# A change to a kernel

A Trainium2 kernel in raw Bass. Each change is traced through the code before it is run; then its result is given, and at the end why.

## The inputs

From the reference program:

~~~python
kernel_name = 'mk_adj_ffn_d1_adj_r2_e88384'
_drawn_inputs = setup_inputs
def setup_inputs(seed: int=0):
    np.random.seed(seed)
    _w = jnp.asarray
    def _rec_inputs():
        import jax
        import jax.numpy as jnp
        _gk = jax.random.key(seed)
        x = -0.0005146 + 1 * jax.random.normal(jax.random.fold_in(_gk, 1), (8, 1024, 128), jnp.float32)
        _a = jax.random.bernoulli(jax.random.fold_in(_gk, 2), 0.015625, (8, 1024, 1024))
        adj = _a.astype(jnp.int32)
        return (x, adj)
    x, adj = _rec_inputs()
    def _L0_gnn_setup():
        import jax, jax.numpy as jnp
        import numpy as np
        B, N, C, OUT, S = (4, 1024, 128, 128, 25)
        DENSITY = 0.008
        key = jax.random.key(seed)
        kA, kX, kW = jax.random.split(key, 3)
        A = jax.random.bernoulli(kA, DENSITY, (B, N, N)).astype(jnp.int32)
        X = jax.random.normal(kX, (B, N, C), dtype=jnp.float32)
        W = jax.random.normal(kW, (2 * C, OUT), dtype=jnp.float32) * np.float32(1.0 / np.sqrt(2 * C))
        b = jnp.zeros((OUT,), dtype=jnp.float32)
        return {'A': A, 'X': X, 'W': W, 'b': b}
    _L0_gnn_all = _L0_gnn_setup()
    _L0_gnn_in = {k: v for k, v in _L0_gnn_all.items() if k in ('W', 'b')}
    del _L0_gnn_all
    def _L0_ffn_setup():
        import jax, jax.numpy as jnp
        import numpy as np
        B, S, H, F, E, K = (8, 2048, 128, 256, 16, 2)
        EPS = 1e-05
        key = jax.random.key(seed)
        ks = jax.random.split(key, 9)
        sc = 0.02
        return {'x': jax.random.normal(ks[0], (B, S, H), dtype=jnp.float32), 'gate_w': jax.random.normal(ks[1], (H, E), dtype=jnp.float32) * sc, 'gate_b': jnp.zeros((E,), dtype=jnp.float32), 'w1': jax.random.normal(ks[2], (E, H, F), dtype=jnp.float32) * sc, 'b1': jnp.zeros((E, F), dtype=jnp.float32), 'w2': jax.random.normal(ks[3], (E, F, H), dtype=jnp.float32) * sc, 'b2': jnp.zeros((E, H), dtype=jnp.float32), 'gamma': jnp.ones((H,), dtype=jnp.float32), 'beta': jnp.zeros((H,), dtype=jnp.float32)}
    _L0_ffn_all = _L0_ffn_setup()
    _L0_ffn_in = {k: v for k, v in _L0_ffn_all.items() if k in ('gate_w', 'gate_b', 'w1', 'b1', 'w2', 'b2', 'gamma', 'beta')}
    del _L0_ffn_all
    return {'x': x, 'adj': adj, 'L0_gnn_W': _L0_gnn_in['W'], 'L0_gnn_b': _L0_gnn_in['b'], 'L0_ffn_gate_w': _L0_ffn_in['gate_w'], 'L0_ffn_gate_b': _L0_ffn_in['gate_b'], 'L0_ffn_w1': _L0_ffn_in['w1'], 'L0_ffn_b1': _L0_ffn_in['b1'], 'L0_ffn_w2': _L0_ffn_in['w2'], 'L0_ffn_b2': _L0_ffn_in['b2'], 'L0_ffn_gamma': _L0_ffn_in['gamma'], 'L0_ffn_beta': _L0_ffn_in['beta']}
def setup_inputs(seed=0):
    import zlib
    import numpy as np
    out = dict(_drawn_inputs(seed))
    spreads = {'L0_gnn_b': (0.0, 0.1),
     'L0_ffn_gate_b': (0.0, 0.27),
     'L0_ffn_b1': (0.0, 0.8),
     'L0_ffn_b2': (0.0, 0.286),
     'L0_ffn_gamma': (1.0, 0.2),
     'L0_ffn_beta': (0.0, 0.1)}
    factors = {'L0_ffn_w1': 3.987, 'L0_ffn_w2': 3.149}
    for name, (base, spread) in spreads.items():
        noise = np.random.default_rng([zlib.crc32(name.encode()), seed]).standard_normal(out[name].shape)
        drawn = base * np.exp(spread * noise) if base else spread * noise
        out[name] = jnp.asarray(drawn.astype(out[name].dtype))
    for name, factor in factors.items():
        out[name] = (out[name] * factor).astype(out[name].dtype)
    return out
~~~

## The kernel

This version passes the check below. Parts that the changes do not touch are left out, as marked.

~~~python
from contextlib import ExitStack
import numpy as np
import concourse.bass as bass
from concourse import mybir
F32 = mybir.dt.float32
F16 = mybir.dt.float16
I32 = mybir.dt.int32
U32 = mybir.dt.uint32
ALU = mybir.AluOpType
ACT = mybir.ActivationFunctionType
AX = mybir.AxisListType
P = 128
B, N, C = 8, 1024, 128
S = 25
E, F = 16, 256
FC = F // P
TILES = B * N // P
GT = 4
GROUPS = TILES // GT
GN = GT * P
BT = N // P
# ... lines 22 to 28 left out
R, L = 5, 5
# ... lines 30 to 35 left out
UNITS = PERIODS * PU
# ... lines 37 to 41 left out
def shape_constants():
# ... lines 43 to 49 left out
    return {"small": first, "priority": np.ascontiguousarray(priority),
            "counting": counting.astype(np.float16)}
HALVES = 2
TR = HALVES * P
QUEUE = B * N + TR
MOE_TILES = 2 * B * N // TR + E
ROW_TILES = E * QUEUE // TR + 1
# ... lines 57 to 69 stand in the diff
    order = [("all", 0)]
    for b in range(1, RUNS):
        order += [("all", b), ("run", b - 1)]
    order += [("run", RUNS - 1), ("degree", 0)]
# ... lines 74 to 80 left out
for _kind, _b, _ in ITEMS:
    BEHIND[_kind, _b] = {"all": _b, "run": _b + 1, "degree": RUNS + 1, "rest": RUNS + 4 + _b,
                         "rest_count": 2 * RUNS + 4}[_kind]
assert max(BEHIND.values()) <= UNITS - PU
def build(nc, x, adj, adj_t, W, b, gate_w, gate_b, w1, b1, w2, b2, gamma, beta, small, priority, counting,
          moe_small, gate_consts, out):
    with ExitStack() as ctx:
        def sb(name, shape, dt=F32):
            return ctx.enter_context(nc.sbuf_tensor(name, shape, dt))
        const = sb("const", [P, 2 * P])
        eps = sb("eps", [P, 1])
        x_sb = sb("x_sb", [P, TILES, C])
        mean_sb = sb("mean_sb", [P, TILES, 2])
# ... lines 94 to 104 stand in the diff
        m_all = sb("m_all", [P, TILES, C])
        w1_sb = sb("w1_sb", [P, E, F])
        w2_sb = sb("w2_sb", [P, E, FC * C])
        b1_sb = sb("b1_sb", [P, E, F])
        b2_sb = sb("b2_sb", [P, E, C])
        expert_loads = (
            (w1_sb[:], w1.rearrange("e p f -> p e f")),
            (b1_sb[:].rearrange("p e f -> p (e f)"), b1.rearrange("e f -> (e f)").partition_broadcast(P)),
            (w2_sb[:].rearrange("p e (k c) -> p e k c", k=FC), w2.rearrange("e (k p) c -> p e k c", p=P)),
# ... lines 114 to 122 stand in the diff
        def sb(name, shape, dt=F32):
            return ctx.enter_context(nc.sbuf_tensor(name, shape, dt))
        def ps(name, shape):
            return ctx.enter_context(nc.psum_tensor(name, shape, F32))
        def sem(name):
            return ctx.enter_context(nc.semaphore(name))
# ... lines 129 to 146 left out
        over = sb("over", [P, 2, GN], F16)
# ... lines 148 to 161 left out
        x_in = sem("x_in")
        adj_in = sem("adj_in")
        pool_ready = sem("pool_ready")
# ... lines 165 to 190 left out
        block = ctx.enter_context(nc.Block())
        @block.sync
        def _(sp):
            sp.dma_start(adj_sb[:], adj_g[0]).then_inc(adj_in, 16)
            sp.dma_start(cnt[:], counting).then_inc(cnt_in, 16)
            sp.dma_start(const[:], small).then_inc(small_in, 16)
            for k in range(4):
                tiles = slice(k * TILES // 4, (k + 1) * TILES // 4)
                sp.dma_start(x_sb[:, tiles, :], x_t[:, tiles, :]).then_inc(x_in, 16)
            with sp.Fori(0, GROUPS - 1) as q:
                sp.wait_ge(edge_ready, q + 1)
                sp.dma_start(adj_sb[:], adj_g[q + 1]).then_inc(adj_in, 16)
        @block.gpsimd
        def _(pool):
            g = nc.gpsimd
            g.memset(eps[:], EPS).then_inc(pool_ready, 1)
            g.memset(beyond_s[:], -float(S)).then_inc(pool_ready, 1)
            g.memset(beyond_l[:], -float(L)).then_inc(pool_ready, 1)
            g.memset(ones_f[:], 1.0).then_inc(pool_ready, 1)
            def sums(q, src, ready, summed):
                dst = run_sum
                pool.wait_ge(ready, q + 1)
                for b in range(2, RUNS + 1):
                    if b > 2:
                        pool.wait_ge(summed, q * (RUNS - 1) + (b - 2))
                    before = src[:, 0, :] if b == 2 else dst[:, b - 3, :]
                    g.tensor_tensor(dst[:, b - 2, :], before, src[:, b - 1, :], ALU.add).then_inc(summed, 1)
            def low_part(gr):
                pool.wait_ge(next_ready, gr + 1)
                g.tensor_tensor(lo_next[:], n_next[:], hi_next[:], ALU.subtract).then_inc(lo_ready, 1)
# ... lines 221 to 280 left out
        def _(pe):
# ... lines 282 to 287 left out
            def unit(q, gr, h, u):
# ... lines 289 to 293 left out
                before = max(k + UNITS if k < u else k for k in same if k != u)
# ... lines 295 to 318 left out
        def _(act):
# ... lines 320 to 338 left out
            def parts(gr):
                if not isinstance(gr, int):
                    act.wait_ge(parts_ready, 2 * gr)
                for t in range(BT):
                    col = bass.ds(gr * BT + t, 1)
# ... lines 344 to 372 left out
        def _(dve):
# ... lines 374 to 481 left out
            dve.wait_ge(item_read, GROUPS * NI)
            v.tensor_tensor(zero_flag[:], zero_flag[:], rest_flag[:], ALU.add).then_inc(flag_steps, 1)
            dve.wait_ge(flag_steps, 1)
            v.reduce_max(flags[:, 0:1], zero_flag[:], AX.X).then_inc(flag_steps, 1)
            dve.wait_ge(flags_summed, 1)
            v.tensor_scalar(flag[:], rank_ps[0][:, 0:1], 0.5, None, ALU.is_gt)
def general_maxima(nc, adj, priority, const, x_sb, mean_sb, rstd, agg_T, flag):
    with ExitStack() as ctx:
        def sb(name, shape, dt=F32):
            return ctx.enter_context(nc.sbuf_tensor(name, shape, dt))
        def sem(name):
            return ctx.enter_context(nc.semaphore(name))
        ident = const[:, 0:P]
# ... lines 495 to 507 left out
        got = sb("got", [P, S, C])
# ... lines 509 to 519 left out
        begun = sem("gen_begun")
# ... lines 521 to 524 left out
        block = ctx.enter_context(nc.Block())
        @block.sync
        def _(sp):
            wanted = sp.value_load(flag[0:1, 0:1], min_val=0, max_val=1)
            with sp.If(wanted > 0):
                sp.dma_start(pri[:], priority).then_inc(pri_in, 16)
                sp.wait_ge(zero_made, 1)
                sp.dma_start(table[:, N, :], zrow[:]).then_inc(table_out, 16)
                with sp.Fori(0, B) as g:
                    for t in range(BT):
                        sp.wait_ge(n_made, g * BT + (t + 1))
                        sp.dma_start(table_b[g, t], n_tile[:]).then_inc(n_stored, 16)
                sp.wait_ge(n_stored, 16 * (TILES + 1))
                sp.wait_ge(table_out, 16)
                sp.sem_inc(table_out, 1)
                sp.dma_start(adj_tile[:], adj_tiles[0]).then_inc(tile_in, 16)
                with sp.Fori(0, TILES - 1) as t:
                    sp.wait_ge(tile_done, t + 1)
                    sp.dma_start(adj_tile[:], adj_tiles[t + 1]).then_inc(tile_in, 16)
        @block.gpsimd
        def _(pool):
            wanted = pool.value_load(flag[0:1, 0:1], min_val=0, max_val=1)
            with pool.If(wanted > 0):
                pool.memset(zrow[:], 0.0).then_inc(zero_made, 1)
                pool.wait_ge(table_out, 17)
                with pool.Fori(0, TILES) as t:
                    pool.wait_ge(nbr_ready, t + 1)
                    pool.sem_inc(begun, 1)
                    for k in range(S):
                        pool.indirect_dma_start(
                            out=got[:, k, :], out_offset=None, in_=table_rows,
                            in_offset=bass.IndirectOffsetOnAxis(ap=nbr[:, k:k + 1], axis=0),
                        ).then_inc(gathered, 16)
        @block.tensor
        def _(pe):
            wanted = pe.value_load(flag[0:1, 0:1], min_val=0, max_val=1)
            with pe.If(wanted > 0):
                with pe.Fori(0, TILES) as t:
                    pe.wait_ge(tile_ready, t + 1)
                    nc.tensor.transpose(turned[:], tile_agg[:], ident).then_inc(tile_turned, 1)
        @block.vector
        def _(dve):
            v = nc.vector
            wanted = dve.value_load(flag[0:1, 0:1], min_val=0, max_val=1)
            with dve.If(wanted > 0):
                dve.sem_inc(n_stored, 16)
                with dve.Fori(0, TILES) as t:
                    tile = bass.ds(t, 1)
                    dve.wait_ge(n_stored, t * 16 + 16)
                    v.tensor_scalar(n_tile[:], x_sb[:, tile, :].rearrange("p a c -> p (a c)"),
                                    mean_sb[:, tile, 0], rstd[:, tile], ALU.subtract,
                                    ALU.mult).then_inc(n_made, 1)
                dve.wait_ge(pri_in, 16)
                with dve.Fori(0, TILES) as t:
                    steps = [0]
                    def after(instruction):
                        steps[0] += 1
                        instruction.then_inc(rank_steps, 1)
                        dve.wait_ge(rank_steps, steps[0])
# ... lines 584 to 591 left out
                    v.tensor_scalar(nbr[:], top[:, 0:S], -1.0, none_row[:, bass.ds(t, 1)],
                                    ALU.mult, ALU.add).then_inc(nbr_ready, 1)
                    after(v.tensor_scalar(floor[:], top[:, S:S + 1], 0.5, LOWEST, ALU.is_gt, ALU.mult))
                    dve.wait_ge(gathered, t * (16 * S) + 16 * S)
                    after(v.tensor_reduce(most[:], got[:].rearrange("p k c -> p c k"), AX.X, ALU.max))
                    after(v.tensor_scalar(most[:], most[:], floor[:], None, ALU.max))
                    v.tensor_scalar(tile_agg[:], most[:], SCALE, None, ALU.mult).then_inc(tile_ready, 1)
                    dve.wait_ge(tile_turned, t + 1)
# ... lines 600 to 606 stand in the diff
        def ps(name, shape, dt=F32):
            return ctx.enter_context(nc.psum_tensor(name, shape, dt))
        def sem(name):
            return ctx.enter_context(nc.semaphore(name))
        ident = const[:, 0:P]
# ... lines 612 to 614 left out
        ones = sb("ones", [1, P])
        gw_sb = sb("gw_sb", [P, E])
        grid = sb("grid", [P, GRID_COLS])
# ... lines 618 to 625 stand in the diff
        st = sb("st", [P, GT, 6])
        mv = sb("mv", [P, 2, GT, 2])
# ... lines 628 to 633 left out
        pick = sb("pick", [P, GT, TOP], U32)
        pickf = sb("pickf", [P, 2, GT])
# ... lines 636 to 644 stand in the diff
        place = sb("place", [P, GT, E])
        picked = sb("picked", [P, 2, GT, E])
# ... lines 647 to 658 stand in the diff
        logit_ps = [ps(f"logit_ps{k}", [P, GT, E]) for k in range(2)]
        place_ps = [ps(f"place_ps{k}", [P, GT, E]) for k in range(2)]
        consts_in = sem("consts_in")
        pool_ready = sem("tok_pool_ready")
        spare_out = sem("spare_out")
# ... lines 664 to 681 left out
        sent_ready = sem("sent_ready")
# ... lines 683 to 686 left out
        slot_ready = sem("slot_ready")
        begun = sem("scatters_begun")
# ... lines 689 to 691 left out
        tails_out = sem("tails_out")
        list_steps = sem("list_steps")
# ... lines 694 to 704 stand in the diff
                (W_sb[:], W.rearrange("(k p) o -> p k o", p=P)),
                (rows[:, 0:C], b.rearrange("(a c) -> a c", a=1)),
                (rows[:, C:C + E], gate_b.rearrange("(a c) -> a c", a=1)),
                (gw_sb[:], gate_w),
                (grid[:], moe_small),
# ... lines 710 to 718 stand in the diff
            sp.wait_ge(weights_in, 16 * len(expert_loads))
            clear_tails(sp, 0)
# ... lines 721 to 729 stand in the diff
                step(GROUPS // 2, j)
        def exists(it, k, lag):
            if not isinstance(it, int):
                return True
            return 0 <= 2 * it + k - lag < GROUPS
        def place_of(it, k, lag):
            return it * 2 + (k - lag), (k - lag) % 2, it + (k - lag) // 2
        @block.gpsimd
# ... lines 738 to 744 stand in the diff
                i, h, _ = place_of(it, k, 6)
                pool.wait_ge(sent_ready, i + 1)
                pool.wait_ge(slot_ready, i + 1)
                pool.sem_inc(begun, 1)
                for c in range(2):
# ... lines 750 to 756 stand in the diff
            for h in range(2):
                pool.wait_ge(scattered[h], 16 * 2 * GT * (GROUPS // 2))
        @block.vector
        def _(dve):
            v = nc.vector
            def stage_n(it, k):
# ... lines 763 to 765 left out
                for a in range(GT):
                    col = bass.ds(i * GT + a, 1)
# ... lines 768 to 770 left out
            def stage_x1(it, k):
                i, h, _ = place_of(it, k, 2)
                tiles = bass.ds(i * GT, GT)
                dve.sem_clear(x1_steps)
                dve.wait_ge(lin_ready, i + 1)
                v.scalar_tensor_tensor(x_sb[:, tiles, :], lin[h][:], 0.0, x_sb[:, tiles, :], ALU.max,
                                       ALU.add).then_inc(x1_steps, 1)
# ... lines 778 to 798 left out
            def stage_top(it, k):
# ... lines 800 to 808 left out
                v.tensor_tensor(gap[:, bass.ds(i * GT, GT)], top2[:, h, :, 1], top2[:, h, :, 0],
                                ALU.subtract).then_inc(gap_ready, 1)
# ... lines 811 to 815 left out
            def stage_pick(it, k):
# ... lines 817 to 826 left out
                v.tensor_tensor(both[:, h, :, :], chosen[:, bass.ds(i * (2 * GT), GT), :],
                                chosen[:, bass.ds(i * (2 * GT) + GT, GT), :], ALU.add).then_inc(both_ready, 1)
                dve.wait_ge(both_ready, i + 1)
                dve.wait_ge(run_ready, i + 1)
                with nc.allow_low_precision(reason="counts up to 128 are exact"):
                    v.tensor_reduce(group_sum[:], both[:, h, :, :].rearrange("p a e -> p e a"), AX.X,
                                    ALU.add).then_inc(pick_steps, 1)
                dve.wait_ge(pick_steps, 7)
                v.tensor_tensor(run[:, bass.ds(i + 1, 1), :], run[:, bass.ds(i, 1), :],
                                group_sum[:].unsqueeze(1), ALU.add).then_inc(run_ready, 1)
            def stage_place(it, k):
                i, h, half = place_of(it, k, 6)
                these = bass.ds(i * (2 * GT), 2 * GT)
# ... lines 840 to 843 left out
                v.tensor_tensor(place[:], place_ps[h][:], queue_start, ALU.add).then_inc(place_steps, 1)
                dve.wait_ge(place_steps, 1)
                v.tensor_tensor(picked[:].rearrange("p c a e -> p c (a e)"),
                                chosen[:, these, :].rearrange("p (c a) e -> p c (a e)", c=2),
# ... lines 848 to 857 stand in the diff
                if exists(it, k, 6):
                    stage_place(it, k)
                if exists(it, k, 4):
                    stage_top(it, k)
                if exists(it, k, 0):
                    stage_n(it, k)
                if exists(it, k, 4):
                    stage_pick(it, k)
                if exists(it, k, 2):
                    stage_m(it, k)
            v.memset(run[:, 0, :], 0.0).then_inc(run_ready, 1)
            v.memset(row["ones"][:], 1.0).then_inc(list_steps, 1)
# ... lines 870 to 874 left out
            def after(instruction):
                nonlocal n
                n += 1
                instruction.then_inc(list_steps, 1)
                dve.wait_ge(list_steps, n)
            dve.wait_ge(list_steps, 2)
            n = 2
            v.tensor_tensor(tail[:], count[0:1, :], queue_start[0:1, 0, :], ALU.add).then_inc(tail_ready, 1)
            after(v.tensor_scalar(row_int[:], count[:], float(TR - 1), None, ALU.add))
            after(v.tensor_scalar(row_int[:], row_int[:], TR.bit_length() - 1, None, ALU.arith_shift_right))
            after(v.tensor_copy(row["tiles"][:], row_int[:]))
            after(v.tensor_tensor_scan(row["upto"][:], row["ones"][:], row["tiles"][:], 0.0, ALU.mult, ALU.add))
# ... lines 887 to 889 left out
            after(v.tensor_reduce(line["expert"][:], past[:], AX.X, ALU.add))
            after(v.tensor_tensor(past[:], past[:], row["tiles"][0:1, :].unsqueeze(1).to_broadcast(wide), ALU.mult))
            after(v.tensor_reduce(line["before"][:], past[:], AX.X, ALU.add))
            after(v.tensor_tensor(line["index"][:], number, line["before"][:], ALU.subtract))
            after(v.tensor_scalar(line["row"][:], line["expert"][:], float(QUEUE // TR), None, ALU.mult))
# ... lines 895 to 907 stand in the diff
            after(v.tensor_tensor(weight_all[:, 1, :], eg[:], weight_all[:, 0, :], ALU.mult))
        @block.scalar
        def _(act):
            s = nc.scalar
            def step(it, k):
                if exists(it, k, 1):
# ... lines 914 to 919 left out
                    s.copy(nT[:, h, :, :], turned[:]).then_inc(nT_ready, 1)
                if exists(it, k, 3):
# ... lines 922 to 925 left out
                    s.copy(mT[:, h, :, :], m_turned_ps[:]).then_inc(mT_ready, 1)
                if exists(it, k, 2):
                    i, h, _ = place_of(it, k, 2)
                    act.wait_ge(x1_stats, i + 1)
                    s.activation(sd[:, h, :], mv[:, h, :, 1], ACT.Sqrt, bias=eps[:]).then_inc(x1_std, 1)
                if exists(it, k, 3):
                    i, h, _ = place_of(it, k, 3)
                    act.wait_ge(m_ready, i + 1)
                    s.copy(m_all[:, bass.ds(i * GT, GT), :], m[:, h, :, :]).then_inc(m_kept, 1)
                if exists(it, k, 5):
                    i, h, half = place_of(it, k, 5)
# ... lines 937 to 943 stand in the diff
            clear_tails(act, 1)
        @block.tensor
        def _(pe):
            t = nc.tensor
            def step(it, k):
# ... lines 949 to 975 left out
                if exists(it, k, 5):
                    i, h, _ = place_of(it, k, 5)
                    if not (isinstance(i, int) and i < 2):
                        pe.wait_ge(slot_ready, i - 1)
# ... lines 980 to 1000 left out
            pe.wait_ge(pool_ready, 2)
            stages(pe, step)
# ... lines 1003 to 1009 stand in the diff
        def ps(name, shape):
            return ctx.enter_context(nc.psum_tensor(name, shape, F32))
# ... lines 1012 to 1018 stand in the diff
        o_sb = sb("o_sb", [P, SLOTS, HALVES, C])
        xT_ps = [ps(f"xT_ps{k}", [P, HALVES, P]) for k in range(2)]
        h_ps = [ps(f"h_ps{k}", [P, HALVES, F]) for k in range(2)]
        hT_ps = [ps(f"hT_ps{k}", [P, HALVES, FC, P]) for k in range(2)]
        o_ps = [ps(f"o_ps{k}", [P, HALVES, C]) for k in range(2)]
        loaded = [sem(f"loaded{k}") for k in range(SLOTS)]
        stored = [sem(f"stored{k}") for k in range(SLOTS)]
        x_turned = sem("x_turned")
        xT_ready = sem("xT_ready")
        inner_ready = sem("inner_ready")
        biased = sem("biased")
# ... lines 1030 to 1044 stand in the diff
                step(MOE_TILES // SLOTS, k)
        def tile_of(it, k, lag):
            if isinstance(it, int) and not 0 <= SLOTS * it + k - lag < MOE_TILES:
                return None
            return it * SLOTS + (k - lag)
        def at(tile):
            return slice(tile, tile + 1) if isinstance(tile, int) else bass.ds(tile, 1)
        def expert_of(engine, tile):
            return engine.value_load(tile_expert[0:1, at(tile)], min_val=0, max_val=E - 1)
        def row_of(engine, tile):
# ... lines 1055 to 1062 stand in the diff
                    return
# ... lines 1064 to 1100 stand in the diff
                    e = expert_of(pe, tile)
                    pe.wait_ge(xT_ready, tile + 1)
                    w = w1_sb[:, bass.ds(e, 1), :].rearrange("p a f -> p (a f)")
                    for u in range(HALVES):
# ... lines 1105 to 1113 left out
                if (tile := tile_of(it, k, 3)) is not None:
                    par = (k - 3) % 2
                    e = expert_of(pe, tile)
                    if not (isinstance(tile, int) and tile < 2):
                        pe.wait_ge(o_ready, tile - 1)
# ... lines 1119 to 1127 left out
        def _(act):
            s = nc.scalar
            def step(it, k):
                if (tile := tile_of(it, k, 0)) is not None:
                    act.wait_ge(x_turned, tile + 1)
                    s.copy(xT[:, k % 2, :, :], xT_ps[k % 2][:]).then_inc(xT_ready, 1)
                if (tile := tile_of(it, k, 2)) is not None:
                    par = (k - 2) % 2
                    act.wait_ge(h_turned, tile + 1)
                    s.activation(hT[:, par, :, :, :], hT_ps[par][:], ACT.Relu).then_inc(relu_ready, 1)
            stages(act, step)
        @block.vector
        def _(dve):
            v = nc.vector
            def step(it, k):
                if (tile := tile_of(it, k, 1)) is not None:
                    par = (k - 1) % 2
                    e = expert_of(dve, tile)
                    dve.wait_ge(inner_ready, tile + 1)
# ... lines 1147 to 1162 stand in the diff
        def sem(name):
# ... lines 1164 to 1170 stand in the diff
        mv = sb("mv2", [P, 2, GT, 2])
        sd = sb("sd2", [P, 2, GT])
        rs = sb("rs2", [P, GT])
        z = sb("z", [P, GT, C])
# ... lines 1175 to 1182 stand in the diff
        y_stats = sem("y_stats")
        y_std = sem("y_std")
        res_steps = sem("res_steps")
# ... lines 1186 to 1191 stand in the diff
            step(0, 1)
            with engine.Fori(1, GROUPS // 2) as it:
                step(it, 0)
                step(it, 1)
            step(GROUPS // 2, 0)
# ... lines 1197 to 1199 left out
        def _(sp):
            sp.dma_start(gamma_sb[:], gamma.partition_broadcast(P)).then_inc(consts_in, 16)
            sp.dma_start(beta_sb[:], beta.partition_broadcast(P)).then_inc(consts_in, 16)
            for h in range(2):
                sp.sem_inc(out_stored[h], 16)
            with sp.Fori(0, GROUPS // 2) as it:
                for h in range(2):
                    sp.wait_ge(res_ready, it * 2 + (h + 1))
                    sp.dma_start(out_g[it * 2 + h], res[:, h, :, :]).then_inc(out_stored[h], 16)
            for h in range(2):
# ... lines 1210 to 1231 stand in the diff
            with act.Fori(0, GROUPS // 2) as it:
                for h in range(2):
                    act.wait_ge(y_stats, it * 2 + (h + 1))
                    s.activation(sd[:, h, :], mv[:, h, :, 1], ACT.Sqrt, bias=eps[:]).then_inc(y_std, 1)
        @block.vector
        def _(dve):
            v = nc.vector
# ... lines 1239 to 1245 stand in the diff
                        before = m_all[:, col, :].rearrange("p a c -> p (a c)") if c == 0 else y[:, h, a, :]
                        ins = v.scalar_tensor_tensor(y[:, h, a, :], got[:, h, c, a, :], weight_all[:, c, col],
                                                     before, ALU.mult, ALU.add)
                    ins.then_inc(y_steps, 1)
                    dve.wait_ge(y_steps, c + 1)
                dve.sem_inc(got_free, 1)
# ... lines 1252 to 1257 left out
                ins.then_inc(y_stats, 1)
            def stage_result(it, k):
# ... lines 1260 to 1266 stand in the diff
                dve.wait_ge(y_std, i + 1)
                v.reciprocal(rs[:], sd[:, h, :]).then_inc(res_steps, 1)
# ... lines 1269 to 1274 left out
                v.tensor_tensor(z[:], z[:], gamma_sb[:].unsqueeze(1).to_broadcast(wide),
                                ALU.mult).then_inc(res_steps, 1)
                dve.wait_ge(res_steps, 4)
                dve.wait_ge(out_stored[h], (it + (k - 1) // 2) * 16 + 16)
                v.tensor_tensor(res[:, h, :, :], z[:], xb[:], ALU.add).then_inc(res_ready, 1)
            def step(it, k):
                if exists(it, k, 0):
                    stage_y(it, k)
                if exists(it, k, 1):
                    stage_result(it, k)
# ... lines 1285 to 1303 left out
~~~

## The check

Each version is built for the chip and then run in the instruction-level simulator with its race detector on. The run must end, and the outputs must be finite and agree with the reference within bounds. A version can fail by a data race, a semaphore race, a deadlock, NaN or inf, wrong values, a read of memory that it has not written, or a refusal by the build. The simulator fills memory that was never written with NaN and refuses most reads of bytes that still belong to an earlier tile. The race detector takes semaphore waits and drains, with what follows from them, as order. Queue order serves between TensorE's matmuls and transposes, except in the row-tile case below; on another engine it does not order a compute instruction's write after an earlier compute instruction's read, whatever the distance. It also counts as data races, when nothing orders them, two engines on one PSUM bank and 32-partition quadrant, reads included; two matmuls from different row tiles of one tiling mode into one bank and quadrant; and two Pool instructions in which different Q7 cores both read or both write the same 16 partitions, the cores being counted from each operand's start partition. A wait on an engine's compute instruction covers its earlier compute instructions. Most reads of SBUF or PSUM bytes last written under another tensor's name are refused, padding included.

## Change 1, to the kernel above

~~~diff
--- before.py
+++ after.py
@@ -57,13 +57,17 @@
 SLOTS = 4
 AHEAD = 3
 GB2 = 2
-GRID_COLS = GT * E + MOE_TILES
+GRID_COLS = GT * E + 2 * TILES + MOE_TILES
+CW = C + 1
+NOWHERE = 2 * B * N
 assert QUEUE % TR == 0 and MOE_TILES % SLOTS == 0 and TR == 1 << (TR.bit_length() - 1)
 def moe_constants():
     start = np.arange(E) * QUEUE
     grid = np.zeros((P, GRID_COLS), np.float32)
     grid[:, 0:GT * E] = np.tile(start, GT)
-    grid[:, GT * E:] = np.arange(MOE_TILES)
+    token = (np.arange(TILES) * P).reshape(GROUPS, 1, GT) + np.arange(2).reshape(1, 2, 1) * B * N
+    grid[:, GT * E:GT * E + 2 * TILES] = token.reshape(-1) + np.arange(P)[:, None]
+    grid[:, GT * E + 2 * TILES:] = np.arange(MOE_TILES)
     before = np.stack([np.triu(np.ones((P, P)), 1), np.ones((P, P))], 1)
     return {"moe_small": grid, "gate_consts": before.astype(np.float16)}
 def ranking_items():
@@ -94,11 +98,10 @@
         rstd = sb("rstd", [P, TILES])
         flag = sb("flag", [P, 1], I32)
         weight_all = sb("weight_all", [P, 2, TILES])
-        slot_all = sb("slot_all", [P, 2 * TILES], I32)
         tile_row = sb("tile_row", [1, MOE_TILES], I32)
         tile_expert = sb("tile_expert", [1, MOE_TILES], I32)
-        rows_in = nc.dram_tensor("rows_in", (ROW_TILES * TR, C), F32).ap()
-        rows_out = nc.dram_tensor("rows_out", (MOE_TILES * TR, C), F32).ap()
+        rows_in = nc.dram_tensor("rows_in", (ROW_TILES * TR, CW), F32).ap()
+        chosen_rows = nc.dram_tensor("chosen_rows", (NOWHERE + 1, C), F32).ap()
         agg_T = sb("agg_T", [P, TILES * P])
         neighbour_maxima(nc, x, adj_t, small, counting, const, eps, x_sb, mean_sb, rstd, agg_T, flag)
         general_maxima(nc, adj, priority, const, x_sb, mean_sb, rstd, agg_T, flag)
@@ -114,9 +117,9 @@
             (b2_sb[:].rearrange("p e c -> p (e c)"), b2.rearrange("e c -> (e c)").partition_broadcast(P)),
         )
         tokens(nc, W, b, gate_w, gate_b, moe_small, gate_consts, x_sb, mean_sb, rstd, agg_T, m_all,
-               weight_all, slot_all, tile_row, tile_expert, rows_in, const, eps, expert_loads)
-        experts(nc, w1_sb, b1_sb, w2_sb, b2_sb, const, tile_row, tile_expert, rows_in, rows_out)
-        results(nc, gamma, beta, out, x_sb, m_all, weight_all, slot_all, rows_out, eps)
+               weight_all, tile_row, tile_expert, rows_in, const, eps, expert_loads)
+        experts(nc, w1_sb, b1_sb, w2_sb, b2_sb, const, tile_row, tile_expert, rows_in, chosen_rows)
+        results(nc, gamma, beta, out, x_sb, m_all, weight_all, chosen_rows, eps)
     return nc
 def neighbour_maxima(nc, x, adj_t, small, counting, const, eps, x_sb, mean_sb, rstd, agg_T, flag):
     with ExitStack() as ctx:
@@ -600,7 +603,7 @@
                     v.tensor_copy(agg_T[:, bass.ds(t * P, P)], turned[:]).then_inc(tile_done, 1)
                     dve.wait_ge(tile_done, t + 1)
 def tokens(nc, W, b, gate_w, gate_b, moe_small, gate_consts, x_sb, mean_sb, rstd, agg_T, m_all,
-           weight_all, slot_all, tile_row, tile_expert, rows_in, const, eps, expert_loads):
+           weight_all, tile_row, tile_expert, rows_in, const, eps, expert_loads):
     with ExitStack() as ctx:
         def sb(name, shape, dt=F32):
             return ctx.enter_context(nc.sbuf_tensor(name, shape, dt))
@@ -618,8 +621,9 @@
         earlier = sb("earlier", [P, 2, P], F16)
         EARLIER, ALL = earlier[:, 0, :], earlier[:, 1, :]
         queue_start = grid[:, 0:GT * E].rearrange("p (a e) -> p a e", a=GT)
-        number = grid[0:1, GT * E:]
-        zeros = sb("zeros", [P, HALVES * C])
+        row_numbers = grid[:, GT * E:GT * E + 2 * TILES]
+        number = grid[0:1, GT * E + 2 * TILES:]
+        nobody = sb("nobody", [P, HALVES, CW])
         n_grp = sb("n_grp", [P, 2, GT, C])
         nT = sb("nT", [P, 2, GT, P])
         aggT = sb("aggT", [P, 2, GT, P])
@@ -636,9 +640,9 @@
         gap = sb("gap", [P, TILES])
         eg = sb("eg", [P, TILES])
         den = sb("den", [P, TILES])
-        send = sb("send", [P, 2, GT, C])
+        send = sb("send", [P, 2, 2, GT, CW])
         chosen = sb("chosen", [P, 2 * TILES, E], F16)
-        place_all = sb("place_all", [P, 2 * TILES])
+        placef = sb("placef", [P, 2 * GT])
         both = sb("both", [P, 2, GT, E], F16)
         group_sum = sb("group_sum", [P, E], F16)
         run = sb("run", [P, GROUPS + 1, E], F16)
@@ -647,12 +651,10 @@
         slot = sb("slot", [P, 2, 2 * GT], I32)
         count = sb("count", [P, E])
         tail = sb("tail", [1, E], I32)
-        row = {k: sb(f"row_{k}", [P, E]) for k in ("tiles", "ones", "upto", "moved")}
+        row = {k: sb(f"row_{k}", [P, E]) for k in ("tiles", "ones", "upto")}
         row_int = sb("row_int", [P, E], I32)
-        moved = sb("moved", [P, 2 * TILES, E])
         past = sb("past", [1, MOE_TILES, E])
         line = {k: sb(f"line_{k}", [1, MOE_TILES]) for k in ("expert", "before", "index", "row")}
-        move = sb("move", [P, 2 * TILES])
         turned = ps("turned", [P, GT, P])
         lin = [ps(f"lin{k}", [P, GT, C]) for k in range(2)]
         m_turned_ps = ps("m_turned_ps", [P, GT, P])
@@ -694,11 +696,12 @@
         block = ctx.enter_context(nc.Block())
         CONST_LOADS = 6
         def clear_tails(engine, first):
+            engine.wait_ge(pool_ready, 3)
             engine.wait_ge(tail_ready, 1)
             for e in range(first, E, 2):
                 start = engine.value_load(tail[0:1, e:e + 1], min_val=0, max_val=E * QUEUE - TR)
-                engine.dma_start(rows_in[bass.ds(start, TR), :].rearrange("(p u) c -> p (u c)", p=P),
-                                 zeros[:]).then_inc(tails_out, 16)
+                engine.dma_start(rows_in[bass.ds(start, TR), :].rearrange("(p u) c -> p u c", p=P),
+                                 nobody[:]).then_inc(tails_out, 16)
         @block.sync
         def _(sp):
             for dst, src in (
@@ -710,9 +713,9 @@
                 (earlier[:], gate_consts),
             ):
                 sp.dma_start(dst, src).then_inc(consts_in, 16)
-            sp.wait_ge(pool_ready, 2)
-            spare = rows_in[E * QUEUE:, :].rearrange("(p r) c -> p (r c)", p=P)
-            sp.dma_start(spare, zeros[:]).then_inc(spare_out, 16)
+            sp.wait_ge(pool_ready, 3)
+            spare = rows_in[E * QUEUE:, :].rearrange("(p u) c -> p u c", p=P)
+            sp.dma_start(spare, nobody[:]).then_inc(spare_out, 16)
             for dst, src in expert_loads:
                 sp.dma_start(dst, src).then_inc(weights_in, 16)
             sp.wait_ge(spare_out, 16)
@@ -721,9 +724,9 @@
             sp.wait_ge(tails_out, 16 * E)
         LAGS = 6
         def stages(engine, step):
-            for j in range(LAGS):
+            for j in range(LAGS + 2):
                 step(0, j)
-            with engine.Fori(LAGS // 2, GROUPS // 2) as it:
+            with engine.Fori(LAGS // 2 + 1, GROUPS // 2) as it:
                 step(it, 0)
                 step(it, 1)
             for j in range(LAGS):
@@ -738,7 +741,9 @@
         def _(pool):
             g = nc.gpsimd
             g.memset(ones[:], 1.0).then_inc(pool_ready, 1)
-            g.memset(zeros[:], 0.0).then_inc(pool_ready, 1)
+            g.memset(nobody[:], 0.0).then_inc(pool_ready, 1)
+            pool.wait_ge(pool_ready, 2)
+            g.memset(nobody[:, :, C:CW], float(NOWHERE)).then_inc(pool_ready, 1)
             def step(it, k):
                 if not exists(it, k, 6):
                     return
@@ -750,7 +755,7 @@
                     for a in range(GT):
                         col = slice(c * GT + a, c * GT + a + 1)
                         pool.indirect_dma_start(
-                            out=rows_in, in_=send[:, h, a, :], in_offset=None,
+                            out=rows_in, in_=send[:, h, c, a, :], in_offset=None,
                             out_offset=bass.IndirectOffsetOnAxis(ap=slot[:, h, col], axis=0),
                         ).then_inc(scattered[h], 16)
             stages(pool, step)
@@ -848,10 +853,10 @@
                                 place[:].rearrange("p a e -> p (a e)").unsqueeze(1).to_broadcast([P, 2, GT * E]),
                                 ALU.mult).then_inc(place_steps, 1)
                 dve.wait_ge(place_steps, 2)
-                v.tensor_reduce(place_all[:, these], picked[:].rearrange("p c a e -> p (c a) e"), AX.X,
+                v.tensor_reduce(placef[:], picked[:].rearrange("p c a e -> p (c a) e"), AX.X,
                                 ALU.add).then_inc(place_steps, 1)
                 dve.wait_ge(place_steps, 3)
-                v.tensor_copy(slot[:, h, :], place_all[:, these]).then_inc(slot_ready, 1)
+                v.tensor_copy(slot[:, h, :], placef[:]).then_inc(slot_ready, 1)
             def step(it, k):
                 if exists(it, k, 2):
                     stage_x1(it, k)
@@ -895,13 +900,6 @@
             after(v.tensor_tensor(line["row"][:], line["row"][:], line["index"][:], ALU.add))
             after(v.tensor_scalar(tile_row[:], line["row"][:], float(ROW_TILES - 1), None, ALU.min))
             after(v.tensor_scalar(tile_expert[:], line["expert"][:], float(E - 1), None, ALU.min))
-            after(v.tensor_tensor(row["moved"][:], row["upto"][:], row["tiles"][:], ALU.subtract))
-            after(v.scalar_tensor_tensor(row["moved"][:], row["moved"][:], float(TR), queue_start[:, 0, :],
-                                         ALU.mult, ALU.subtract))
-            after(v.tensor_tensor(moved[:], chosen[:], row["moved"][:].unsqueeze(1).to_broadcast([P, 2 * TILES, E]),
-                                  ALU.mult))
-            after(v.tensor_reduce(move[:], moved[:], AX.X, ALU.add))
-            after(v.tensor_tensor(slot_all[:], move[:], place_all[:], ALU.add))
             dve.wait_ge(exp_ready, 1)
             after(v.tensor_scalar(den[:], eg[:], 1.0, None, ALU.add))
             after(v.reciprocal(weight_all[:, 0, :], den[:]))
@@ -937,7 +935,10 @@
                     act.wait_ge(m_kept, i + 1)
                     if not (isinstance(i, int) and i < 2):
                         act.wait_ge(scattered[h], half * (16 * 2 * GT))
-                    s.copy(send[:, h, :, :], m_all[:, bass.ds(i * GT, GT), :]).then_inc(sent_ready, 1)
+                    for c in range(2):
+                        s.copy(send[:, h, c, :, 0:C], m_all[:, bass.ds(i * GT, GT), :])
+                    s.copy(send[:, h, :, :, C],
+                           row_numbers[:, bass.ds(i * (2 * GT), 2 * GT)].rearrange("p (c a) -> p c a", c=2)).then_inc(sent_ready, 1)
             stages(act, step)
             act.wait_ge(gap_ready, GROUPS)
             s.activation(eg[:], gap[:], ACT.Exp).then_inc(exp_ready, 1)
@@ -1003,7 +1004,7 @@
             pe.wait_ge(run_ready, GROUPS + 1)
             pe.wait_ge(slot_ready, GROUPS)
             t.matmul(place_ps[0][:, 0, :], ALL, run[:, GROUPS, :], start=True, stop=True).then_inc(counted, 1)
-def experts(nc, w1_sb, b1_sb, w2_sb, b2_sb, const, tile_row, tile_expert, rows_in, rows_out):
+def experts(nc, w1_sb, b1_sb, w2_sb, b2_sb, const, tile_row, tile_expert, rows_in, chosen_rows):
     with ExitStack() as ctx:
         def sb(name, shape, dt=F32):
             return ctx.enter_context(nc.sbuf_tensor(name, shape, dt))
@@ -1012,7 +1013,8 @@
         def sem(name):
             return ctx.enter_context(nc.semaphore(name))
         ident = const[:, 0:P]
-        x_in = sb("x_in", [P, SLOTS, HALVES, C])
+        x_in = sb("x_in", [P, SLOTS, HALVES, CW])
+        target = sb("target", [P, SLOTS, HALVES], I32)
         xT = sb("xT", [P, 2, HALVES, P])
         h_in = sb("h_in", [P, 2, HALVES, F])
         hT = sb("hT", [P, 2, HALVES, FC, P])
@@ -1030,15 +1032,16 @@
         h_turned = sem("h_turned")
         relu_ready = sem("relu_ready")
         outer_ready = sem("outer_ready")
+        target_ready = sem("target_ready")
         o_ready = sem("o_ready")
+        begun = sem("stores_begun")
         tiles_in = rows_in.rearrange("(t p u) c -> t p u c", p=P, u=HALVES)
-        tiles_out = rows_out.rearrange("(t p u) c -> t p u c", p=P, u=HALVES)
         block = ctx.enter_context(nc.Block())
         LAST = 3
         def stages(engine, step):
-            for k in range(SLOTS):
+            for k in range(2 * SLOTS):
                 step(0, k)
-            with engine.Fori(1, MOE_TILES // SLOTS) as it:
+            with engine.Fori(2, MOE_TILES // SLOTS) as it:
                 for k in range(SLOTS):
                     step(it, k)
             for k in range(LAST):
@@ -1055,8 +1058,6 @@
             return engine.value_load(tile_row[0:1, at(tile)], min_val=0, max_val=ROW_TILES - 1)
         @block.sync
         def _(sp):
-            for k in range(SLOTS):
-                sp.sem_inc(stored[k], 16)
             def load(it, k, lag):
                 tile = tile_of(it, k, lag)
                 if tile is None:
@@ -1064,37 +1065,41 @@
                 slot = (k - lag) % SLOTS
                 row = row_of(sp, tile)
                 if not (isinstance(tile, int) and tile < SLOTS):
-                    sp.wait_ge(x_turned, tile - SLOTS + 1)
+                    sp.wait_ge(target_ready, tile - SLOTS + 1)
                 sp.dma_start(x_in[:, slot, :, :], tiles_in[row]).then_inc(loaded[slot], 16)
-            def store(it, k):
-                tile = tile_of(it, k, LAST)
-                if tile is None:
-                    return
-                slot = (k - LAST) % SLOTS
-                sp.wait_ge(o_ready, tile + 1)
-                sp.dma_start(tiles_out[tile], o_sb[:, slot, :, :]).then_inc(stored[slot], 16)
-            for k in range(AHEAD):
-                load(0, k, 0)
-            def step(it, k):
-                load(it, k, -AHEAD)
-                store(it, k)
-            for k in range(SLOTS):
-                step(0, k)
+            for tile in range(AHEAD):
+                load(0, tile, 0)
+            for j in range(SLOTS):
+                load(0, j, -AHEAD)
             with sp.Fori(1, MOE_TILES // SLOTS - 1) as it:
                 for k in range(SLOTS):
-                    step(it, k)
-            for k in range(SLOTS + LAST):
-                step(MOE_TILES // SLOTS - 1, k)
+                    load(it, k, -AHEAD)
             for k in range(SLOTS):
-                sp.wait_ge(stored[k], 16 * (MOE_TILES // SLOTS + 1))
+                load(MOE_TILES // SLOTS - 1, k, -AHEAD)
+        @block.gpsimd
+        def _(pool):
+            def step(it, k):
+                if (tile := tile_of(it, k, LAST)) is not None:
+                    slot = (k - LAST) % SLOTS
+                    pool.wait_ge(o_ready, tile + 1)
+                    pool.sem_inc(begun, 1)
+                    for u in range(HALVES):
+                        pool.indirect_dma_start(
+                            out=chosen_rows, in_=o_sb[:, slot, u, :], in_offset=None,
+                            out_offset=bass.IndirectOffsetOnAxis(ap=target[:, slot, u:u + 1], axis=0),
+                        ).then_inc(stored[slot], 16)
+            stages(pool, step)
+            for k in range(SLOTS):
+                pool.wait_ge(stored[k], 16 * HALVES * (MOE_TILES // SLOTS))
         @block.tensor
         def _(pe):
             t = nc.tensor
             def step(it, k):
                 if (tile := tile_of(it, k, 0)) is not None:
-                    pe.wait_ge(loaded[k], it * 16 + 16)
+                    slot = k % SLOTS
+                    pe.wait_ge(loaded[slot], it * 16 + (16 * (k // SLOTS) + 16))
                     for u in range(HALVES):
-                        ins = t.transpose(xT_ps[k % 2][:, u, :], x_in[:, k, u, :], ident)
+                        ins = t.transpose(xT_ps[k % 2][:, u, :], x_in[:, slot, u, 0:C], ident)
                     ins.then_inc(x_turned, 1)
                 if (tile := tile_of(it, k, 1)) is not None:
                     par = (k - 1) % 2
@@ -1147,16 +1152,21 @@
                     v.tensor_tensor(h_in[:, par, :, :], h_ps[par][:],
                                     b1_sb[:, bass.ds(e, 1), :].to_broadcast([P, HALVES, F]),
                                     ALU.add).then_inc(biased, 1)
+                    slot = (k - 1) % SLOTS
+                    if not (isinstance(tile, int) and tile < SLOTS):
+                        dve.wait_ge(stored[slot], (it + (k - 1) // SLOTS) * (16 * HALVES))
+                    v.tensor_copy(target[:, slot, :], x_in[:, slot, :, C]).then_inc(target_ready, 1)
                 if (tile := tile_of(it, k, 3)) is not None:
                     par, slot = (k - 3) % 2, (k - 3) % SLOTS
                     e = expert_of(dve, tile)
-                    dve.wait_ge(stored[slot], (it + (k - 3) // SLOTS) * 16 + 16)
+                    if not (isinstance(tile, int) and tile < SLOTS):
+                        dve.wait_ge(stored[slot], (it + (k - 3) // SLOTS) * (16 * HALVES))
                     dve.wait_ge(outer_ready, tile + 1)
                     v.tensor_tensor(o_sb[:, slot, :, :], o_ps[par][:],
                                     b2_sb[:, bass.ds(e, 1), :].to_broadcast([P, HALVES, C]),
                                     ALU.add).then_inc(o_ready, 1)
             stages(dve, step)
-def results(nc, gamma, beta, out, x_sb, m_all, weight_all, slot_all, rows_out, eps):
+def results(nc, gamma, beta, out, x_sb, m_all, weight_all, chosen_rows, eps):
     with ExitStack() as ctx:
         def sb(name, shape, dt=F32):
             return ctx.enter_context(nc.sbuf_tensor(name, shape, dt))
@@ -1164,7 +1174,6 @@
             return ctx.enter_context(nc.semaphore(name))
         gamma_sb = sb("gamma_sb", [P, C])
         beta_sb = sb("beta_sb", [P, C])
-        names = sb("names", [P, GB2, 2 * GT], I32)
         got = sb("got2", [P, GB2, 2, GT, C])
         y = sb("y", [P, 2, GT, C])
         st = sb("st2", [P, GT, 6])
@@ -1175,8 +1184,6 @@
         xb = sb("xb", [P, GT, C])
         res = sb("res", [P, 2, GT, C])
         consts_in = sem("res_consts_in")
-        names_ready = sem("names_ready")
-        names_seen = sem("names_seen")
         got_free = sem("got_free")
         fetched = [sem(f"fetched{k}") for k in range(GB2)]
         y_steps = sem("y_steps")
@@ -1186,6 +1193,7 @@
         res_ready = sem("res_ready")
         out_stored = [sem(f"out_stored{k}") for k in range(2)]
         out_g = out.rearrange("b (g a p) c -> (b g) p a c", p=P, a=GT)
+        chosen_g = chosen_rows[0:NOWHERE, :].rearrange("(c g a p) f -> g c p a f", c=2, a=GT, p=P)
         block = ctx.enter_context(nc.Block())
         def pairs(engine, step):
             step(0, 0)
@@ -1210,22 +1218,13 @@
                 sp.wait_ge(out_stored[h], 16 * (GROUPS // 2 + 1))
         @block.gpsimd
         def _(pool):
-            g = nc.gpsimd
             pool.sem_inc(got_free, GB2)
             with pool.Fori(0, GROUPS // GB2) as it:
                 for k in range(GB2):
                     i = it * GB2 + k
                     pool.wait_ge(got_free, i + 1)
-                    g.tensor_copy(names[:, k, :], slot_all[:, bass.ds(i * (2 * GT), 2 * GT)]).then_inc(names_ready, 1)
-                    pool.wait_ge(names_ready, i + 1)
-                    pool.sem_inc(names_seen, 1)
                     for c in range(2):
-                        for a in range(GT):
-                            col = slice(c * GT + a, c * GT + a + 1)
-                            pool.indirect_dma_start(
-                                out=got[:, k, c, a, :], out_offset=None, in_=rows_out,
-                                in_offset=bass.IndirectOffsetOnAxis(ap=names[:, k, col], axis=0),
-                            ).then_inc(fetched[k], 16)
+                        pool.dma_start(got[:, k, c, :, :], chosen_g[i, c]).then_inc(fetched[k], 16)
         @block.scalar
         def _(act):
             s = nc.scalar
@@ -1239,7 +1238,7 @@
             def stage_y(it, h):
                 i = it * 2 + h
                 dve.sem_clear(y_steps)
-                dve.wait_ge(fetched[h], it * (16 * 2 * GT) + 16 * 2 * GT)
+                dve.wait_ge(fetched[h], it * (16 * 2) + 16 * 2)
                 for c in range(2):
                     for a in range(GT):
                         col = bass.ds(i * GT + a, 1)
@@ -1260,7 +1259,8 @@
                 h = (k - 1) % 2
                 i = it * 2 + (k - 1)
                 dve.sem_clear(res_steps)
-                dve.wait_ge(res_ready, i)
+                if not (isinstance(i, int) and i < 1):
+                    dve.wait_ge(res_ready, i)
                 wide = [P, GT, C]
                 v.tensor_tensor(xb[:], x_sb[:, bass.ds(i * GT, GT), :],
                                 beta_sb[:].unsqueeze(1).to_broadcast(wide), ALU.add).then_inc(res_steps, 1)
~~~

### Trace

1. Hunks in order.
- Constants: `GRID_COLS` 64+64 becomes 64+128+64; `CW`=129; `NOWHERE`=16384; `grid` gains token numbers.
- `build`: `slot_all` and `rows_out` go; `rows_in` is 129 wide; `chosen_rows` has 16385 rows.
- `tokens` buffers: `row_numbers`, `nobody`, a wider `send`, `placef`; `moved` and `move` go.
- `clear_tails` and the spare store read `nobody` after `pool_ready` 3.
- `tokens.stages` peels 8 steps, and the loop starts at 4.
- Pool makes two memsets of `nobody`; the scatter reads `send[:, h, c, a, :]`.
- `stage_place` reduces into `placef`; the `slot_all` arithmetic goes.
- ACT makes three copies into `send`.
- `experts`: `x_in` is wider; `target`, `target_ready` and `begun` are new; 8 steps are peeled; the SP store goes; a Pool scatter writes `chosen_rows`; loads wait on `target_ready`; the `stored` counts change.
- `results`: plain DMAs from `chosen_g`; `fetched` counts 32 per trip; one wait is skipped at i=0.

2. Sizes. TILES=64, GROUPS=16, TR=256, QUEUE=8448, MOE_TILES=64+16=80. Step 1 used 64 for the last term, so the grid actually grows from 144 to 272 columns. ROW_TILES=529.

3. Token numbers. Column g·8+c·4+a holds (g·4+a)·128+p+c·8192. `chosen_g` is "(c g a p)" with g=16, which gives row c·8192+g·512+a·128+p. These agree. `chosen_g[i, c]` is [p, a, f] with 512-byte runs, matching `got[:, k, c, :, :]`. Values up to 16384 are exact in fp32.

4. `nobody`. The second memset follows `pool.wait_ge(pool_ready, 2)` and raises the count to 3, which SP and ACT wait for. PE's wait for 2 still covers `ones`, because both increments come in order from one engine. Closed.

5. `tokens.stages`. Peeled j=0..7 stand for it=0..3, the loop runs it=4..7, and the tail runs j=0..5 at it=8. With lag 6, the peeled steps give i=0 and 1 as ints. The loop gives i=2..9 and the tail 10..15. For ACT at lag 5, j=7 gives i=2, h=0, half=1, and waits for `scattered[0]` ≥128, which is group 0's eight DMAs. At it=4, k=0: i=3, h=1, half=4−3=1. The counts are consistent.

6. `send` writes. The three ACT copies write disjoint bytes, all after the `scattered[h]` wait. Only the last increments `sent_ready`, and a wait on a compute instruction covers the engine's earlier compute instructions. The Pool scatter waits on `sent_ready`. A row starts at a multiple of 516 bytes, so it is fp32 aligned.

7. Is `placef` rewritten while the previous copy still reads it? The copy `slot[:, h, :] <- placef` of group i increments `slot_ready`. The reduce of group i+1 follows `dve.wait_ge(place_steps, 1)` and `dve.wait_ge(place_steps, 2)`. Those increments come from DVE instructions issued after that copy, so the waits cover it. Closed.

8. `experts.stages`. Peeled k=0..7, loop it=2..19, tail k=0..2 at it=20. For PE at k=5: slot 1, waiting for `loaded[1]` ≥32, the second load of that slot. At it=2, k=0: tile 8, wait ≥48, the third load. At it=19, k=3: tile 79, wait ≥320. Transposes read `x_in[:, slot, u, 0:C]`, which is [128,128].

9. SP loads. Tiles 0..2 come first, then j=0..3 gives 3..6. The loop it=1..18 gives 7..78. The last four calls give 79 and then None. The slot is (k+3)%4, which equals tile%4.

10. Reuse of `x_in`. The load of tile T waits for `target_ready` ≥ T−3, the copy of tile T−4. That copy follows `dve.wait_ge(inner_ready, tile + 1)`. `inner_ready` comes from matmuls that follow `xT_ready`, which follows `x_turned`, which follows `loaded`. So both the PE read and the DVE read of the slot come before the reload, and the DVE read comes after the load. The line incrementing `inner_ready` is left out.

11. Reuse of `target` and `o_sb`. For tile 4 (k=5), the DVE waits for `stored[0]` ≥(0+1)·32, tile 0's two scatters. At it=2, k=0: tile 7, slot 3, wait (2−1)·32=32, which is tile 3. At lag 3, it=2, k=0: tile 5, slot 1, wait 32. The final Pool wait is 16·2·20=640 per slot. Only one tile's pair is in flight per slot, since the next pair needs `o_ready`, and that follows the full wait.

12. Is there a cycle? The target copy of tile T, at step T+1, needs the stores of T−4. Those need `o_ready` of T−4, issued on DVE at step T−1. The load of T needs `target_ready` of T−4, from step T−3. Every dependence points backwards, so there is no deadlock. Pool's wait on `o_ready` ≥ tile+1 covers the earlier target copy of that tile, two steps before on DVE.

13. What do the scatters write? Real rows carry unique targets. Padding rows, from the tails and from the spare tile 528, carry 16384. An expert whose count is not a multiple of 256 has padding in its last tile. With about 16384 rows over 16 experts, many tiles have padding, and the surplus tiles among the 80 are entirely padding.

14. Take a surplus tile. Pool issues u=0 and then u=1, with no wait between them:
`pool.indirect_dma_start(out=chosen_rows, in_=o_sb[:, slot, u, :], ...)`.
Both write row 16384 of `chosen_rows`. The next tile's pair waits only on `o_ready`, and that follows `stored[slot]` of the tile four earlier. So up to eight DMAs write the same 512 bytes with nothing ordering them. The Trainium skill, "DMA: Bandwidth & Descriptors", states that two DMAs on the same engine or queue are not ordered and that only the completion semaphore orders them. It also asks for unique indices within one scatter, and here up to 128 indices repeat. The existing scatter into `rows_in` has unique slots, so it gives no cover for this case. Surplus tiles exist: the tile total is at most 64+16 and reaches 80 only in the extreme, and even then partial tiles put padding in both halves, since rows are "(p u)". This write-after-write is unordered on every schedule.

15. Values. Row 16384 is never read, because `chosen_g` stops at `NOWHERE`. Every row below it is written once, since each token has two choices. The output would be right if the race went uncounted.

16. `results`. Two DMAs per trip give `fetched[h]` = 32·(it+1), which matches the wait. `got_free` is unchanged. The skipped `res_ready` wait was ≥0. The removed `names` waits guarded only `names`. Pool waits for all stores before the block ends.

17. Space. `send` grows from 4096 to 8256 bytes per partition, while `moved` (8 KiB) is removed. The total cannot be formed from the printed lines.

18. Weighing. Counts, indices and buffer reuse all close. The one open fault is step 14: several unordered DMAs write the dump row of `chosen_rows`. The check counts unordered DRAM accesses as a data race. Whether the detector follows indirect destinations row by row, the Trainium skill does not say. The forecast is a data race at the first tile with padding in both halves, with a pass as the main alternative.

Verdict before the run: it fails with a data race (chance of passing: 36 in 100).

### Result

The version failed with a data race.

~~~text
RaceCondition: Single-core race (core 0)
WRITE(chosen_rows) without proper synchronization with prior op WRITE(chosen_rows) that updates stored1 to 16, but this WRITE only waited on stored1 >= 0. Both are SDMA packets (numbered per (queue, engine) ring, over the whole run, in the order their producers registered them): prior is packets on SWDGE queue 0 (qPoolDynamic) engines 12,13,14,15 (#130 on engine 0); current is packets on SWDGE queue 0 (qPoolDynamic) engines 12,13,14,15 (#131 on engine 0): the two DMAs spray these bytes over their engines differently (or the simulator does not know which engine moves which byte of one of them,  [cut]
Prior Instruction I-6094 :  PL DMACopy out=[dt.float32@chosen_rows_set:[[128, 16385], [1, 128]]] in=[dt.float32@o_sb_set+256:[[1024, 128], [1, 128]], dt.int32@target_set+2:[[8, 128], [1, 1]], R[Pool_last_index_6092]] queue=qPoolDynamic mode=Copy oob_is_err=True cce_op=AluOpType.bypass single_packet=False ant_dge_precooked=False  update:S[stored1]+=16
Current Instruction I-6097 :  PL DMACopy out=[dt.float32@chosen_rows_set:[[128, 16385], [1, 128]]] in=[dt.float32@o_sb_set+384:[[1024, 128], [1, 128]], dt.int32@target_set+3:[[8, 128], [1, 1]], R[Pool_last_index_6095]] queue=qPoolDynamic mode=Copy oob_is_err=True cce_op=AluOpType.bypass single_packet=False ant_dge_precooked=False  update:S[stored1]+=16
~~~

## Trying a fix

Step 14 found it: I-6094 and I-6097 are slot 1's u=0 and u=1 scatters, whose padding repeats row 16384 of `chosen_rows`; the message is cut. Waits would leave repeats inside one DMA, so each slot, half and partition gets its own dump row.

~~~diff
--- before.py
+++ after.py
@@ -58,7 +58,10 @@
 AHEAD = 3
 GB2 = 2
-GRID_COLS = GT * E + 2 * TILES + MOE_TILES
+SPILL_AT = GT * E + 2 * TILES
+NUMBER_AT = SPILL_AT + SLOTS * HALVES
+GRID_COLS = NUMBER_AT + MOE_TILES
 CW = C + 1
 NOWHERE = 2 * B * N
+CHOSEN_ROWS = NOWHERE + SLOTS * HALVES * P
 assert QUEUE % TR == 0 and MOE_TILES % SLOTS == 0 and TR == 1 << (TR.bit_length() - 1)
 def moe_constants():
@@ -68,5 +71,6 @@
     token = (np.arange(TILES) * P).reshape(GROUPS, 1, GT) + np.arange(2).reshape(1, 2, 1) * B * N
     grid[:, GT * E:GT * E + 2 * TILES] = token.reshape(-1) + np.arange(P)[:, None]
-    grid[:, GT * E + 2 * TILES:] = np.arange(MOE_TILES)
+    grid[:, SPILL_AT:NUMBER_AT] = NOWHERE + np.arange(SLOTS * HALVES) * P + np.arange(P)[:, None]
+    grid[:, NUMBER_AT:] = np.arange(MOE_TILES)
     before = np.stack([np.triu(np.ones((P, P)), 1), np.ones((P, P))], 1)
     return {"moe_small": grid, "gate_consts": before.astype(np.float16)}
@@ -102,5 +106,5 @@
         tile_expert = sb("tile_expert", [1, MOE_TILES], I32)
         rows_in = nc.dram_tensor("rows_in", (ROW_TILES * TR, CW), F32).ap()
-        chosen_rows = nc.dram_tensor("chosen_rows", (NOWHERE + 1, C), F32).ap()
+        chosen_rows = nc.dram_tensor("chosen_rows", (CHOSEN_ROWS, C), F32).ap()
         agg_T = sb("agg_T", [P, TILES * P])
         neighbour_maxima(nc, x, adj_t, small, counting, const, eps, x_sb, mean_sb, rstd, agg_T, flag)
@@ -119,5 +123,5 @@
         tokens(nc, W, b, gate_w, gate_b, moe_small, gate_consts, x_sb, mean_sb, rstd, agg_T, m_all,
                weight_all, tile_row, tile_expert, rows_in, const, eps, expert_loads)
-        experts(nc, w1_sb, b1_sb, w2_sb, b2_sb, const, tile_row, tile_expert, rows_in, chosen_rows)
+        experts(nc, w1_sb, b1_sb, w2_sb, b2_sb, const, tile_row, tile_expert, rows_in, chosen_rows, moe_small)
         results(nc, gamma, beta, out, x_sb, m_all, weight_all, chosen_rows, eps)
     return nc
@@ -623,5 +627,5 @@
         queue_start = grid[:, 0:GT * E].rearrange("p (a e) -> p a e", a=GT)
         row_numbers = grid[:, GT * E:GT * E + 2 * TILES]
-        number = grid[0:1, GT * E + 2 * TILES:]
+        number = grid[0:1, NUMBER_AT:]
         nobody = sb("nobody", [P, HALVES, CW])
         n_grp = sb("n_grp", [P, 2, GT, C])
@@ -744,5 +748,5 @@
             g.memset(nobody[:], 0.0).then_inc(pool_ready, 1)
             pool.wait_ge(pool_ready, 2)
-            g.memset(nobody[:, :, C:CW], float(NOWHERE)).then_inc(pool_ready, 1)
+            g.memset(nobody[:, :, C:CW], float(CHOSEN_ROWS)).then_inc(pool_ready, 1)
             def step(it, k):
                 if not exists(it, k, 6):
@@ -1005,5 +1009,5 @@
             pe.wait_ge(slot_ready, GROUPS)
             t.matmul(place_ps[0][:, 0, :], ALL, run[:, GROUPS, :], start=True, stop=True).then_inc(counted, 1)
-def experts(nc, w1_sb, b1_sb, w2_sb, b2_sb, const, tile_row, tile_expert, rows_in, chosen_rows):
+def experts(nc, w1_sb, b1_sb, w2_sb, b2_sb, const, tile_row, tile_expert, rows_in, chosen_rows, moe_small):
     with ExitStack() as ctx:
         def sb(name, shape, dt=F32):
@@ -1016,4 +1020,5 @@
         x_in = sb("x_in", [P, SLOTS, HALVES, CW])
         target = sb("target", [P, SLOTS, HALVES], I32)
+        spill = sb("spill", [P, SLOTS, HALVES])
         xT = sb("xT", [P, 2, HALVES, P])
         h_in = sb("h_in", [P, 2, HALVES, F])
@@ -1034,4 +1039,5 @@
         outer_ready = sem("outer_ready")
         target_ready = sem("target_ready")
+        spill_in = sem("spill_in")
         o_ready = sem("o_ready")
         begun = sem("stores_begun")
@@ -1059,4 +1065,5 @@
         @block.sync
         def _(sp):
+            sp.dma_start(spill[:].rearrange("p s u -> p (s u)"), moe_small[:, SPILL_AT:NUMBER_AT]).then_inc(spill_in, 16)
             def load(it, k, lag):
                 tile = tile_of(it, k, lag)
@@ -1156,5 +1163,6 @@
                     if not (isinstance(tile, int) and tile < SLOTS):
                         dve.wait_ge(stored[slot], (it + (k - 1) // SLOTS) * (16 * HALVES))
-                    v.tensor_copy(target[:, slot, :], x_in[:, slot, :, C]).then_inc(target_ready, 1)
+                    v.tensor_tensor(target[:, slot, :], x_in[:, slot, :, C], spill[:, slot, :],
+                                    ALU.min).then_inc(target_ready, 1)
                 if (tile := tile_of(it, k, 3)) is not None:
                     par, slot = (k - 3) % 2, (k - 3) % SLOTS
@@ -1166,4 +1174,5 @@
                                     b2_sb[:, bass.ds(e, 1), :].to_broadcast([P, HALVES, C]),
                                     ALU.add).then_inc(o_ready, 1)
+            dve.wait_ge(spill_in, 16)
             stages(dve, step)
 def results(nc, gamma, beta, out, x_sb, m_all, weight_all, chosen_rows, eps):
~~~

Real targets stay below 16384 and survive the minimum; padding takes one of 1024 rows, unique across four slots, two halves and 128 partitions. Reuse of a slot is already ordered through `stored`, `o_ready` and Pool's wait. The table costs 32 bytes per partition in `experts` and 32 more in `grid`. Left are the space total, and a fault in `results` that the first race hid, such as the changed fetches. A pass is likelier than not. Chance of passing: 77 in 100.

The patched version passed the check.

The run confirms that one dump row per slot, half and partition removes the write overlap; the patched version was not run on a chip. The patch cures the fault for the check. It adds no wait between scatters and keeps the change's direct path to `chosen_rows`, at the price of 1023 more rows there, 32 bytes per partition in each of `spill` and `grid`, and one load with its wait. Those parts were tested only together.

## Why change 1 failed

The Trainium skill, "DMA: Bandwidth & Descriptors", gives the rule: two writes by DMAs on one queue are not ordered, only the completion semaphore orders them, and scatter indices must be unique within one DMA. Before the change, each tile's plain store through `tiles_out[tile]` had its own rows of `rows_out`, so stores in flight never met.

By the same page a repeated row keeps one writer's data, and `chosen_g` stops before row 16384.

On a chip. Only the checker objects to this; by the code and the pages no harm to the result on a chip follows (not run).

The trace in hindsight. The forecast was right, and step 14 decided it. Step 1 is false in "64+64 becomes 64+128+64": the last term is `MOE_TILES`=80, so 144 becomes 272, as step 2 corrected. Step 14 overstates in "even then partial tiles put padding in both halves": that needs at least two padding rows, since a single one lands only in u=1. Step 14 is also false in "reaches 80 only in the extreme": the 16384 rows fill exactly 64 tiles and each of the 16 experts adds less than one tile of padding, so the total is at most 79 and at least one surplus tile always exists. Step 10 rested on the left-out increment of `inner_ready`. The doubt of step 18 is settled by the two runs: the patched version keeps the same unordered pair of scatters with distinct targets and passes, so the detector follows indirect destinations by row.

To carry over. When a change scatters padded tiles through indirect DMAs, check where the padding rows go. With a shared dump row, DMAs that no completion semaphore orders write the same bytes, even if nothing reads that row, and no wait can separate the repeats inside one DMA.
